# A change to a kernel

A Trainium2 kernel in Tile. Each change is traced through the code before it is run; then its result is given, and at the end why.

## The inputs

The reference program's inputs, by name, type and shape:

~~~text
L0_attn_x: float32 [1, 2048, 512]
L0_attn_w_qkv: float32 [1536, 512]
L0_attn_b_qkv: float32 [1536]
L0_attn_w_out: float32 [512, 512]
L0_attn_b_out: float32 [512]
L0_ffn_gate_W_packed: int32 [4096, 256]
L0_ffn_gate_scales: float32 [4096, 16]
L0_ffn_up_W_packed: int32 [4096, 256]
L0_ffn_up_scales: float32 [4096, 16]
L0_ffn_down_W_packed: int32 [512, 2048]
L0_ffn_down_scales: float32 [512, 128]
~~~

## The kernel

This version passes the check below. Lines that stand in the diff are not repeated here, as marked.

~~~python
# ... lines 1 to 6 stand in the diff
from concourse.masks import make_identity
from concourse._compat import with_exitstack
F32 = mybir.dt.float32
F32R = mybir.dt.float32r
F16 = mybir.dt.float16
U32 = mybir.dt.uint32
I32 = mybir.dt.int32
AF = mybir.ActivationFunctionType
ALU = mybir.AluOpType
AX = mybir.AxisListType
P = 128
S = 2048
D = 512
H = 16
HD = 32
NT = S // P
NB = S // 512
NC = 16
NQ = 4
EPS = 1e-5
# ... lines 27 to 36 stand in the diff
    PSUM = bass.MemoryType.PSUM
    def pool(stack, name, bufs=1, **kw):
        return stack.enter_context(tc.tile_pool(name=name, bufs=bufs, reuse_waits="tile", **kw))
    const = pool(ctx, "const")
    res = pool(ctx, "res")
    small = pool(ctx, "small", 2)
# ... lines 43 to 112 stand in the diff
                nc.vector.tensor_scalar(sgn, w, 12, 0x8000, ALU.logical_shift_left, ALU.bitwise_and)
                nc.vector.scalar_tensor_tensor(sgn, w, 24, sgn, ALU.logical_shift_left, ALU.bitwise_or)
                f16 = mag.bitcast(F16)
                v16 = val.rearrange("p n b -> p (n b)")
# ... lines 117 to 129 stand in the diff
                gu = psb.tile([P, 2, 512], F32, tag="b", name=f"gu_{nm}")
                xh, xl = xT[tb]
                for j, wt in enumerate((wg, wu)):
                    for k in range(4):
                        cols = slice((k // 2) * 256 + b * P, (k // 2) * 256 + (b + 1) * P)
                        mm3(
                            gu[:, j, :], wt[:, 0, k % 2, cols], wt[:, 1, k % 2, cols], xh[:, k, :], xl[:, k, :],
                            k == 0, k == 3,
                        )
                t1 = ap.tile([P, 512], F32, tag="t1", name=f"t1_{nm}")
                nc.scalar.activation(t1, gu[:, 0, :], AF.Square)
                nc.vector.scalar_tensor_tensor(t1, t1, 1.0 / GELU_B, gu[:, 0, :], ALU.add, ALU.mult)
                nc.scalar.activation(t1, t1, AF.Tanh, scale=GELU_A * GELU_B)
                t2 = ap.tile([P, 512], F32, tag="t2", name=f"t2_{nm}")
                nc.vector.scalar_tensor_tensor(t2, t1, 1.0, gu[:, 0, :], ALU.add, ALU.mult)
                nc.vector.tensor_tensor(t2, t2, gu[:, 1, :], ALU.mult)
                ih = ap.tile([P, 512], F32R, tag="ih", name=f"ih_{nm}")
                il = ap.tile([P, 512], F32R, tag="il", name=f"il_{nm}")
                nc.scalar.copy(ih, t2)
                nc.vector.tensor_tensor(il, t2, ih.bitcast(F32), ALU.subtract)
                return ih, il
            pos = {}
            def down(c, tb, b, wd, ih, il):
                for i in range(4):
                    t = 4 * tb + i
                    if b == 0:
                        pos[i] = bank(i, [P, 512], f"po_{phase}_{c}_{t}")
                    po = pos[i]
                    cols = bass.ts(i, P)
                    mm3(po, ih[:, cols], il[:, cols], wd[:, 0, b, :], wd[:, 1, b, :], b == 0, b == 1)
                    if b == 1:
# ... lines 161 to 187 stand in the diff
        with ExitStack() as st:
            qkp = pool(st, "qk")
# ... lines 190 to 205 stand in the diff
            nc.sync.dma_start(out=bv_sb, in_=bv.partition_broadcast(P))
            bo_sb = an.tile([P, D], F32, tag="avs", name="bo_sb")
            nc.sync.dma_start(out=bo_sb, in_=bo.partition_broadcast(P))
            def split(src, hi, lo):
# ... lines 210 to 220 stand in the diff
                    f = half_row(f"wv_{i}", F32).rearrange("p (k n) -> p k n", k=2)
# ... lines 222 to 259 stand in the diff
                nc.gpsimd.memset(m, 0.0)
                nc.gpsimd.affine_select(
                    out=m, in_=m, compare_op=ALU.is_ge, fill=MASKED, base=0, pattern=[[step, P]],
                    channel_multiplier=-step,
                )
                mr = qkp.tile([P, P], F32R, tag=f"mask_{nm}", name=f"maskr_{nm}")
# ... lines 266 to 350 stand in the diff
                    split(wf, w[:, 0], w[:, 1])
                    wo_of[j] = w
                w = wo_of[j]
                yield
# ... lines 355 to 416 stand in the diff
                if parts[0][0] == 0:
                    avs_of[0] = bank(2, [3 * HD, 512], f"av_{h}_{g}")
                av = avs_of[0]
                for n, (c, w, o) in enumerate(parts):
                    for b in range(2):
                        nc.tensor.matmul(
                            av[:, 512 - w :], lhsT=v[:, c, :], rhs=ph[:, b, o : o + w],
                            start=(c == 0 and b == 0), stop=(c == 4 * g + 3 and b == 1),
                        )
                if c == 4 * g + 3:
                    finish_block(h, g, av)
            def late():
# ... lines 429 to 468 stand in the diff
    L0_attn_b_qkv,
    L0_attn_w_out,
    L0_attn_b_out,
    L0_ffn_gate_W_packed,
    L0_ffn_gate_scales,
    L0_ffn_up_W_packed,
    L0_ffn_up_scales,
    L0_ffn_down_W_packed,
    L0_ffn_down_scales,
):
    import numpy as np
    import concourse.bacc as bacc
    from concourse.bass_utils import run_bass_kernel_spmd
    def rows(w):
        return np.asarray(w).reshape(NC, P, 2, 2, -1)
    def code_chunks(w):
        return rows(w).transpose(0, 4, 3, 2, 1).reshape(NC, P, 1, 512)
    def scale_chunks(s):
        return rows(s).transpose(0, 4, 3, 2, 1).reshape(NC, 8, 1, 512)
    down_codes = np.asarray(L0_ffn_down_W_packed).T.reshape(NC, P, 1, D)
    down_scales = np.asarray(L0_ffn_down_scales).T.reshape(NC, 8, 1, D)
    wqkv, bqkv = np.asarray(L0_attn_w_qkv), np.asarray(L0_attn_b_qkv)
    layout = {
        "x": np.asarray(L0_attn_x).reshape(S, D),
        "codes": np.concatenate(
            [code_chunks(L0_ffn_gate_W_packed), code_chunks(L0_ffn_up_W_packed), down_codes], axis=2
        ),
        "scales": np.concatenate(
            [scale_chunks(L0_ffn_gate_scales), scale_chunks(L0_ffn_up_scales), down_scales], axis=2
        ),
        "wqk": wqkv[: 2 * D].reshape(2, NQ, P, 2, P, 2).transpose(1, 4, 3, 5, 0, 2).reshape(NQ, P, 4, 2 * P),
        "bqk": bqkv[: 2 * D].reshape(2, NQ, P).transpose(2, 1, 0),
        "wv": wqkv[2 * D :].reshape(D, 2, P, 2).transpose(2, 1, 3, 0).reshape(P, 4, D),
        "bv": bqkv[2 * D :],
        "wo": np.asarray(L0_attn_w_out).T.reshape(NQ, P, D),
        "bo": np.asarray(L0_attn_b_out),
    }
    nc = bacc.Bacc("TRN2", target_bir_lowering=False, num_devices=1)
    arrays, t = {}, {}
    for name, a in layout.items():
        a = np.ascontiguousarray(a)
        arrays[f"in_{name}"] = a
        t[name] = nc.dram_tensor(f"in_{name}", a.shape, mybir.dt.from_np(a.dtype), kind="ExternalInput").ap()
    out = nc.dram_tensor("out_0", (S, D), F32, kind="ExternalOutput").ap()
    with tile.TileContext(nc, schedule_with_timeline_sim=True) as tc:
        macaron_kernel(
            tc, t["x"], t["codes"], t["scales"], t["wqk"], t["bqk"], t["wv"], t["bv"], t["wo"], t["bo"], out,
        )
    r = run_bass_kernel_spmd(nc, [arrays], core_ids=[0])
    return r.results[0]["out_0"].reshape(1, S, D)
~~~

## The check

Each version is built for the chip and then run in the instruction-level simulator with its race detector on. The run must end, and the outputs must be finite and agree with the reference within bounds. A version can fail by a data race, a semaphore race, a deadlock, NaN or inf, wrong values, a read of memory that it has not written, or a refusal by the build. The simulator fills memory that was never written with NaN and refuses most reads of bytes that still belong to an earlier tile. Tile gives a tile its slot at its first write; tiles of one tag take their slots in the order in which the code first writes them, while other ready work may be reordered; a deadlock over slots is found when the kernel is built.

## Change 1, to the kernel above

~~~diff
--- before.py
+++ after.py
@@ -1,6 +1,5 @@
-import itertools
 import math
-from contextlib import ExitStack
+from contextlib import ExitStack, nullcontext
 import concourse.bass as bass
 import concourse.tile as tile
 from concourse import mybir
@@ -27,10 +26,20 @@
 MASKED = -1e30
 GELU_A = 0.7978845608028654
 GELU_B = 0.044715
+OUTS = 1200
+SPRI = 0
+RPRI = 0
 PF_BUFS = 4
-LAG = 3
-HI = "AAAD"
-LO = "PDPP"
+LAG = 5
+SLACK_NS = 1000000
+TWICE = 0
+LATE0 = 2
+XN = 4
+NVEC = (0,)
+POOL_LO = 2
+LATE1 = 3000
+LATE_AT = 2000
+LEAD = 0
 @with_exitstack
 def macaron_kernel(ctx: ExitStack, tc: tile.TileContext, x, codes, scales, wqk, bqk, wv, bv, wo, bo, out):
     nc = tc.nc
@@ -43,70 +52,91 @@
     psb = pool(ctx, "psb", 2, space=PSUM)
     psm = pool(ctx, "psm", space=PSUM)
     def bank(i, shape, name):
-        tag = ("m", "m", "av", "misc")[i]
-        return psm.tile(shape, F32, tag=tag, name=name, bufs=2 if i < 2 else 1)
+        tag = "av" if i == 2 else "m"
+        return psm.tile(shape, F32, tag=tag, name=name, bufs=1 if i == 2 else 3)
     big = pool(ctx, "big")
     def xt_tile(tb, part, name):
-        tag = "ph" if part == 0 or tb == 0 else ("o", "low", "rb")[tb - 1]
-        return big.tile([P, 4, 512], F32R, tag=tag, name=name, bufs=5 if tag == "ph" else 1)
+        return big.tile([P, 4, 512], F32R, tag="ph", name=name, bufs=8)
+    def spare(name, dtype):
+        return big.tile([P, 2, 1024], dtype, tag="ex", name=name, bufs=2)
     xs = []
-    for t in range(NT):
-        xt = res.tile([P, D], F32, tag=f"x{t}", name=f"x{t}")
-        nc.sync.dma_start(out=xt, in_=x[t * P : (t + 1) * P, :])
-        xs.append(xt)
+    def load_x(n):
+        for t in range(len(xs), n):
+            xt = res.tile([P, D], F32, tag=f"x{t}", name=f"x{t}")
+            nc.sync.dma_start(out=xt, in_=x[t * P : (t + 1) * P, :])
+            xs.append(xt)
+    load_x(2)
     ident = const.tile([P, P], F32, tag="ident", name="ident")
     make_identity(nc, ident)
     ident_r = const.tile([P, P], F32R, tag="ident_r", name="ident_r")
     nc.vector.tensor_copy(ident_r, ident)
     eps = const.tile([P, 1], F32, tag="eps", name="eps")
     nc.gpsimd.memset(eps, EPS)
+    warm = const.tile([P, 1], F32, tag="warm", name="warm")
+    nc.scalar.activation(warm, eps, AF.Sqrt)
     def mm3(ps, lh, ll, rh, rl, first, last):
         nc.tensor.matmul(ps, lhsT=lh, rhs=rh, start=first, stop=False)
         nc.tensor.matmul(ps, lhsT=lh, rhs=rl, start=False, stop=False)
         nc.tensor.matmul(ps, lhsT=ll, rhs=rh, start=False, stop=last)
-    def norm_transposed(phase, tb):
+    def norm_transposed(phase, tb, row_tile, spread=False, early=False):
         nm = f"{phase}_{tb}"
         mv = small.tile([P, 4, 2], F32, tag="mv", name=f"mv_{nm}")
+        rstd = small.tile([P, 4], F32, tag="rstd", name=f"rstd_{nm}")
+        def root(i, n):
+            nc.scalar.activation(rstd[:, i : i + n], mv[:, i : i + n, 1], AF.Sqrt, bias=eps)
+            nc.vector.reciprocal(rstd[:, i : i + n], rstd[:, i : i + n])
         for i in range(4):
             st = small.tile([P, 6], F32, tag="st", name=f"st_{nm}_{i}")
             nc.vector.bn_stats(out=st, in_=xs[4 * tb + i])
-            nc.vector.bn_aggr(out=mv[:, i, :], in_=st)
-        rstd = small.tile([P, 4], F32, tag="rstd", name=f"rstd_{nm}")
-        nc.scalar.activation(rstd, mv[:, :, 1], AF.Sqrt, bias=eps)
-        nc.vector.reciprocal(rstd, rstd)
+            stats = nc.vector.bn_aggr(out=mv[:, i, :], in_=st)
+            if early:
+                root(i, 1)
+        if not early:
+            root(0, 4)
+        if spread:
+            neg = small.tile([P, 4], F32, tag="neg", name=f"neg_{nm}")
+            nc.vector.tensor_scalar(neg, mv[:, :, 0], -1.0, None, ALU.mult)
         xh = xt_tile(tb, 0, f"xh_{nm}")
         xl = xt_tile(tb, 1, f"xl_{nm}")
         for i in range(4):
-            xn = small.tile([P, D], F32, tag="xn", name=f"xn_{nm}_{i}")
-            nc.vector.tensor_scalar(
-                xn, xs[4 * tb + i], mv[:, i, 0:1], rstd[:, i : i + 1], ALU.subtract, ALU.mult
-            )
+            xn = row_tile(f"xn_{nm}_{i}")
+            if spread:
+                nc.scalar.activation(xn, xs[4 * tb + i], AF.Identity, bias=neg[:, i : i + 1])
+                nc.scalar.mul(xn, xn, rstd[:, i : i + 1])
+            else:
+                nc.vector.tensor_scalar(
+                    xn, xs[4 * tb + i], mv[:, i, 0:1], rstd[:, i : i + 1], ALU.subtract, ALU.mult
+                )
             xnv = xn.rearrange("t (jc p b) -> t jc b p", jc=2, b=2)
             pt = bank(i, [P, 4, P], f"pt_{nm}_{i}")
             for k in range(4):
                 nc.tensor.transpose(pt[:, k, :], xnv[:, k // 2, k % 2, :], ident)
             cols = bass.ts(i, P)
             nc.scalar.copy(xh[:, :, cols], pt)
-            nc.vector.tensor_tensor(xl[:, :, cols], pt, xh[:, :, cols].bitcast(F32), ALU.subtract)
-        return xh, xl
-    def ffn(phase, finish):
+            lo = nc.gpsimd if spread else nc.vector
+            lo.tensor_tensor(xl[:, :, cols], pt, xh[:, :, cols].bitcast(F32), ALU.subtract)
+        return xh, xl, stats.ins
+    def ffn(phase, blocks, finish):
         with ExitStack() as st:
-            wp = pool(st, f"w{phase}", 2)
             dq = pool(st, f"dq{phase}", 2)
+            wp = pool(st, f"w{phase}", 1)
             ap = pool(st, f"act{phase}", 3)
+            def row_tile(name):
+                return ap.tile([P, 512], F32, tag="xn", name=name, bufs=2)
+            wd_of = {}
             def load_codes(m, c):
                 nm = f"{phase}_{m}_{c}"
-                pk = dq.tile([P, 512], I32, tag="pk", name=f"pk_{nm}", bufs=3)
+                pk = dq.tile([P, 512], I32, tag="pk", name=f"pk_{nm}")
                 nc.sync.dma_start(out=pk, in_=codes[c, :, m, :])
-                sc = dq.tile([P, 512], F32, tag="sc", name=f"sc_{nm}", bufs=3)
+                sc = dq.tile([P, 512], F32, tag="sc", name=f"sc_{nm}")
                 nc.sync.dma_start(out=sc, in_=scales[c, :, m, :].unsqueeze(1).to_broadcast([8, 16, 512]))
                 return pk, sc
             def dequant(m, c, pk, sc):
                 nm = f"{phase}_{m}_{c}"
                 w = pk.bitcast(U32)
-                mag = dq.tile([P, 512], U32, tag="mag", name=f"mag_{nm}", bufs=1)
-                sgn = dq.tile([P, 512], U32, tag="sgn", name=f"sgn_{nm}", bufs=1)
-                val = dq.tile([P, 512, 2], F16, tag="val", name=f"val_{nm}", bufs=1)
+                mag = dq.tile([P, 512], U32, tag="mag", name=f"mag_{nm}")
+                sgn = dq.tile([P, 512], U32, tag="sgn", name=f"sgn_{nm}")
+                val = dq.tile([P, 512, 2], F16, tag="val", name=f"val_{nm}")
                 nc.vector.tensor_scalar(mag, w, 9, 0x0E00, ALU.logical_shift_left, ALU.bitwise_and)
                 nc.vector.scalar_tensor_tensor(mag, w, 21, mag, ALU.logical_shift_left, ALU.bitwise_or)
                 nc.vector.tensor_scalar(mag, mag, 0x0E000E00, 0x40004000, ALU.bitwise_and, ALU.bitwise_or)
@@ -117,13 +147,21 @@
                 nc.vector.tensor_scalar(v16, f16, 2.0, -4.0, ALU.mult, ALU.add)
                 nc.vector.tensor_tensor(v16, f16, v16, ALU.min)
                 v32 = v16.bitcast(U32)
-                nc.vector.scalar_tensor_tensor(v32, sgn, 0x80008000, v32, ALU.bitwise_and, ALU.bitwise_or)
+                last[0] = nc.vector.scalar_tensor_tensor(
+                    v32, sgn, 0x80008000, v32, ALU.bitwise_and, ALU.bitwise_or
+                ).ins
                 wf = dq.tile([P, 2, 512], F32, tag="wf", name=f"wf_{nm}")
+                end = nc.gpsimd if c == 0 and m > 0 else nc.vector
                 for b in range(2):
                     nc.vector.scalar_tensor_tensor(wf[:, b, :], val[:, :, b], 0.25, sc, ALU.mult, ALU.mult)
-                wt = wp.tile([P, 2, 2, 512], F32R, tag=f"w{m}", name=f"w_{nm}")
+                if m < 2 and c % 2 == 0:
+                    wt = spare(f"w_{nm}", F32R).rearrange("p i (b n) -> p i b n", b=2)
+                else:
+                    wt = wp.tile([P, 2, 2, 512], F32R, tag=f"w{m}", name=f"w_{nm}", bufs=1 + m // 2)
                 nc.scalar.copy(wt[:, 0], wf)
-                nc.vector.tensor_tensor(wt[:, 1], wf, wt[:, 0].bitcast(F32), ALU.subtract)
+                end.tensor_tensor(wt[:, 1], wf, wt[:, 0].bitcast(F32), ALU.subtract)
+                if m == 2:
+                    wd_of[c] = wt
                 return wt
             def gate_up(c, tb, b, wg, wu):
                 nm = f"{phase}_{c}_{tb}_{b}"
@@ -161,27 +199,47 @@
                         nc.vector.scalar_tensor_tensor(xs[t], po, 0.25, xs[t], ALU.mult, ALU.add)
                         if c == NC - 1:
                             finish(t)
-            cd = [load_codes(m, 0) for m in range(3)]
-            ws = [dequant(m, 0, *cd[m]) for m in range(3)]
+            last = [None]
+            def in_order():
+                return tc.issue_after(last[0]) if last[0] is not None else nullcontext()
+            def norm(n, tb):
+                xh, xl, last[0] = norm_transposed(f"f{phase}", tb, row_tile, spread=True, early=n == 0)
+                xT[tb] = xh, xl
+            load_x(4)
+            cd = []
+            for m, n in enumerate((4, 8, NT)):
+                cd.append(load_codes(m, 0))
+                load_x(n)
             xT = {}
+            norm(0, blocks[0])
+            ws = [dequant(0, 0, *cd[0])]
+            with in_order():
+                ws.append(dequant(1, 0, *cd[1]))
             pending = []
             for c in range(NC):
                 nxt = []
-                for tb in range(NB):
-                    if c == 0:
-                        xT[tb] = norm_transposed(f"f{phase}", tb)
+                for n, tb in enumerate(blocks):
                     for b in range(2):
-                        pending.append((c, tb, b, ws[2], *gate_up(c, tb, b, ws[0], ws[1])))
+                        pending.append((c, tb, b, gate_up(c, tb, b, ws[0], ws[1])))
                         if len(pending) > 2:
-                            down(*pending.pop(0))
-                    if c + 1 < NC and tb < 3:
-                        nxt.append(dequant(tb, c + 1, *load_codes(tb, c + 1)))
+                            p = pending.pop(0)
+                            down(*p[:3], wd_of[p[0]], *p[3])
+                        if c == 0 and b == 0 and n + 1 < NB:
+                            with in_order():
+                                norm(n + 1, blocks[n + 1])
+                    if c == 0 and n == 0:
+                        with in_order():
+                            dequant(2, 0, *cd[2])
+                    if c + 1 < NC and len(nxt) < 3 and (c > 0 or n > 0):
+                        with in_order() if c == 0 else nullcontext():
+                            nxt.append(dequant(len(nxt), c + 1, *load_codes(len(nxt), c + 1)))
                 ws = nxt
             for p in pending:
-                down(*p)
+                down(*p[:3], wd_of[p[0]], *p[3])
     qd = tc.dram_tile([2, H, HD, S], F32, name="qd")
     kd = tc.dram_tile([2, H, HD, S], F32, name="kd")
     vd = tc.dram_tile([H, P, NT, 2 * HD], F32, name="vd")
+    od = tc.dram_tile([NQ, NB, 2, P, 512], F32, name="od")
     dd = tc.dram_tile([NQ, NB, 4, 512], F32, name="dd")
     rd = tc.dram_tile([NQ, NB, 4, 512], F32, name="rd")
     def attention():
@@ -190,16 +248,29 @@
             pp = pool(st, "pp")
             an = pool(st, "an", 2)
             KR = 3 * HD
-            NQK = 3
-            q_t = [qkp.tile([P, S], F32R, tag=f"q{i}", name=f"q{i}") for i in range(NQK)]
-            k_t = [qkp.tile([P, S], F32R, tag=f"k{i}", name=f"k{i}") for i in range(NQK)]
-            v_t = [qkp.tile([P, NT, 3 * HD], F32R, tag=f"v{i}", name=f"v{i}") for i in range(2)]
+            NQK = 2
+            q_t, k_t, v_t = [], [], []
+            for i in range(NQK):
+                q_t.append(qkp.tile([P, S], F32R, tag=f"q{i}", name=f"q{i}"))
+                k_t.append(qkp.tile([P, S], F32R, tag=f"k{i}", name=f"k{i}"))
+                v_t.append(qkp.tile([P, NT, 3 * HD], F32R, tag=f"v{i}", name=f"v{i}"))
             def half_row(name, dtype=F32R):
                 return pp.tile([P, 1024], dtype, tag="pf", name=name, bufs=PF_BUFS)
             def pair(name, dtype=F32R):
                 return an.tile([P, 2, 512], dtype, tag="pair", name=name)
             def single(name):
                 return an.tile([P, 512], F32, tag="single", name=name)
+            load_ns = {"A": 0.0, "D": 0.0, "P": 0.0}
+            engines = {"A": nc.scalar, "D": nc.vector, "P": nc.gpsimd}
+            def charge(e, ns):
+                load_ns[e] += ns
+                top = max(load_ns.values())
+                for k in load_ns:
+                    load_ns[k] = max(load_ns[k], top - SLACK_NS)
+            def pick(names, costs):
+                _, e, ns = min((load_ns[e] + ns, e, ns) for e, ns in zip(names, costs))
+                charge(e, ns)
+                return engines[e]
             bqk_sb = an.tile([P, NQ, 2], F32, tag="bqk", name="bqk_sb", bufs=1)
             nc.sync.dma_start(out=bqk_sb, in_=bqk)
             bv_sb = an.tile([P, D], F32, tag="avs", name="bv_sb")
@@ -210,11 +281,12 @@
                 nc.scalar.copy(hi, src)
                 nc.vector.tensor_tensor(lo, src, hi.bitcast(F32), ALU.subtract)
             def load_wqk(j):
-                f = half_row(f"wqk_{j}", F32)
-                nc.sync.dma_start(out=f, in_=wqk[j].rearrange("p k n -> p (k n)"))
-                hi, lo = half_row(f"wqkh_{j}"), half_row(f"wqkl_{j}")
-                split(f, hi, lo)
-                return [t.rearrange("p (k n) -> p k n", k=4) for t in (hi, lo)]
+                hi, lo = (an.tile([P, 4, 2 * P], F32R, tag=f"wqk{i}", name=f"wqk{i}_{j}", bufs=1) for i in range(2))
+                for k in range(0, 4, 2):
+                    f = single(f"wqk_{j}_{k}").rearrange("p (k n) -> p k n", k=2)
+                    nc.sync.dma_start(out=f, in_=wqk[j, :, k : k + 2])
+                    split(f, hi[:, k : k + 2], lo[:, k : k + 2])
+                return hi, lo
             def load_wv():
                 hi, lo = (t[NQK - 1].rearrange("p (k n) -> p k n", k=4) for t in (q_t, k_t))
                 for i in range(2):
@@ -222,38 +294,42 @@
                     nc.sync.dma_start(out=f, in_=wv[:, 2 * i : 2 * i + 2])
                     split(f, hi[:, 2 * i : 2 * i + 2], lo[:, 2 * i : 2 * i + 2])
                 return hi, lo
-            def values_of(t, xh, xl, wvh, wvl, pv):
-                cols = bass.ts(t % 4, P)
-                for k in range(4):
-                    mm3(pv, xh[:, k, cols], xl[:, k, cols], wvh[:, k], wvl[:, k], k == 0, k == 3)
-                v32 = single(f"v32_{t}")
-                nc.vector.tensor_tensor(v32, pv, bv_sb, ALU.add)
-                v32h = v32.rearrange("p (h d) -> p h d", h=H)
-                vhl = pair(f"vhl_{t}").rearrange("p a n -> p (a n)").rearrange("p (h c d) -> p h c d", h=H, c=2)
-                nc.scalar.copy(vhl[:, :, 0, :], v32h)
-                nc.gpsimd.tensor_tensor(vhl[:, :, 1, :], v32h, vhl[:, :, 0, :].bitcast(F32), ALU.subtract)
-                nc.sync.dma_start(
-                    out=vd[:, :, t, :].rearrange("h p d -> p h d"),
-                    in_=vhl.bitcast(F32).rearrange("p h c d -> p h (c d)"),
-                )
-            def queries_keys(j, tb, w_hl, xh, xl):
+            def values(t, xh, xl, wvh, wvl):
+                pv = psb.tile([P, 2, 512], F32, tag="b", name=f"pv_{t}")
+                vhl = spare(f"vhl_{t}", F32R).rearrange("p n (h c d) -> p n h c d", h=H, c=2)
+                for n in range(2):
+                    cols = bass.ts((t + n) % 4, P)
+                    for k in range(4):
+                        mm3(pv[:, n], xh[:, k, cols], xl[:, k, cols], wvh[:, k], wvl[:, k], k == 0, k == 3)
+                    v32 = single(f"v32_{t + n}")
+                    nc.vector.tensor_tensor(v32, pv[:, n], bv_sb, ALU.add)
+                    v32h = v32.rearrange("p (h d) -> p h d", h=H)
+                    nc.scalar.copy(vhl[:, n, :, 0], v32h)
+                    nc.gpsimd.tensor_tensor(vhl[:, n, :, 1], v32h, vhl[:, n, :, 0].bitcast(F32), ALU.subtract)
+                    nc.sync.dma_start(
+                        out=vd[:, :, t + n, :].rearrange("h p d -> p h d"),
+                        in_=vhl[:, n].bitcast(F32).rearrange("p h c d -> p h (c d)"),
+                    )
+            def queries_keys(j, tb, w_hl):
                 wh, wl = w_hl
-                pq = psb.tile([P, 2, 512], F32, tag="b", name=f"pq_{j}_{tb}")
+                xh, xl = xT[tb]
+                ps = psb.tile([P, 2, 512], F32, tag="b", name=f"pq_{j}_{tb}")
                 for w, dst in ((0, qd), (1, kd)):
                     cols = bass.ts(w, P)
                     for k in range(4):
-                        mm3(pq[:, w], wh[:, k, cols], wl[:, k, cols], xh[:, k, :], xl[:, k, :], k == 0, k == 3)
+                        mm3(ps[:, w], wh[:, k, cols], wl[:, k, cols], xh[:, k, :], xl[:, k, :], k == 0, k == 3)
                     hl = pair(f"qhl_{j}_{w}_{tb}")
                     bias = bqk_sb[:, j, w : w + 1]
-                    nc.scalar.activation(hl[:, 0], pq[:, w], AF.Identity, bias=bias)
+                    nc.scalar.activation(hl[:, 0], ps[:, w], AF.Identity, bias=bias)
                     nc.vector.scalar_tensor_tensor(
-                        hl[:, 1], pq[:, w], bias, hl[:, 0].bitcast(F32), ALU.add, ALU.subtract
+                        hl[:, 1], ps[:, w], bias, hl[:, 0].bitcast(F32), ALU.add, ALU.subtract
                     )
-                    for c in range(2):
-                        nc.sync.dma_start(
-                            out=dst[c, 4 * j : 4 * j + 4, :, bass.ts(tb, 512)].rearrange("a d n -> (a d) n"),
-                            in_=hl[:, c].bitcast(F32),
-                        )
+                    charge("A", 571)
+                    charge("D", 663)
+                    nc.sync.dma_start(
+                        out=dst[:, 4 * j : 4 * j + 4, :, bass.ts(tb, 512)].rearrange("c a d n -> (a d) c n"),
+                        in_=hl.bitcast(F32),
+                    )
             masks = []
             for nm, step in (("qk", -1), ("kq", 1)):
                 m = single(f"mask_{nm}")[:, :P]
@@ -266,85 +342,63 @@
                 nc.vector.tensor_copy(mr, m)
                 masks.append(mr)
             mask_qk, mask_kq = masks
-            wvh, wvl = load_wv()
-            w_hl = load_wqk(0)
-            xT = []
-            for tb in range(NB):
-                xh, xl = norm_transposed("a", tb)
-                xT.append((xh, xl))
-                for i in range(0, 4, 2):
-                    t = 4 * tb + i
-                    pv = psb.tile([P, 2, 512], F32, tag="b", name=f"pv_{t}")
-                    for n in range(2):
-                        nc.gpsimd.tensor_tensor(xs[t + n], xs[t + n], bo_sb, ALU.add)
-                        values_of(t + n, xh, xl, wvh, wvl, pv[:, n])
-                queries_keys(0, tb, w_hl, xh, xl)
-            ones = single("ones")
-            nc.gpsimd.memset(ones, 1.0)
-            for t in k_t:
-                for c in range(4):
-                    nc.vector.tensor_copy(t[KR : KR + 2, bass.ts(c, 512)], ones[KR : KR + 2, :])
-            for t in v_t:
-                nc.vector.tensor_copy(t[:, :, 2 * HD :], ones.rearrange("p (a b) -> p a b", b=HD))
-            def load(h):
+            def load(h, g):
                 q, k = q_t[h % NQK], k_t[h % NQK]
-                for n, c in enumerate((0, 0, 1)):
-                    nc.sync.dma_start(out=q[HD * n : HD * (n + 1), :].bitcast(F32), in_=qd[c, h])
-                for n, c in enumerate((0, 1, 0)):
-                    nc.sync.dma_start(out=k[HD * n : HD * (n + 1), :].bitcast(F32), in_=kd[c, h])
+                cols = bass.ts(g, 512)
+                for t, d, one, two in ((k, kd, 2 * HD, 0), (q, qd, 0, HD)):
+                    nc.sync.dma_start(out=t[two : two + 2 * HD, cols].bitcast(F32), in_=d[:, h, :, cols])
+                    nc.sync.dma_start(out=t[one : one + HD, cols].bitcast(F32), in_=d[0, h, :, cols])
             def load_v(h):
                 nc.sync.dma_start(out=v_t[h % 2][:, :, 0 : 2 * HD].bitcast(F32), in_=vd[h])
-            def maxima(h):
+            def maxima(h, blocks):
                 q, k = q_t[h % NQK], k_t[h % NQK]
-                for g in range(NB):
+                for g in blocks:
                     parts = an.tile([P, 4, g + 1], F32, tag="parts", name=f"parts_{h}_{g}", padded_shape=[P, 4, 4])
-                    for i in range(4):
+                    for b, i in [(b, i) for b in reversed(range(g + 1)) for i in range(4)]:
                         qt = 4 * g + i
-                        n = (qt + 1) * P
-                        for kk in range(0, n, 512):
-                            w = min(512, n - kk)
-                            last = kk + w == n
-                            ps = bank(0, [P, 512], f"pm_{h}_{qt}_{kk}")
-                            nc.tensor.matmul(
-                                ps[:, :w], lhsT=q[0:KR, bass.ts(qt, P)], rhs=k[0:KR, kk : kk + w],
-                                start=True, stop=not last,
-                            )
-                            if last:
-                                nc.tensor.matmul(ps[:, w - P : w], lhsT=ident_r, rhs=mask_qk, start=False, stop=True)
-                            b = kk // 512
-                            nc.vector.tensor_reduce(parts[:, i, b : b + 1], ps[:, :w], AX.X, ALU.max)
-                            if i == 3 and last:
-                                nmax = an.tile([P, 4], F32, tag="nmax", name=f"nmax_{h}_{g}")
-                                nc.vector.tensor_reduce(nmax, parts, AX.X, ALU.max, negate=True)
-                                nm = an.tile([P, 4, 2], F32R, tag="nm", name=f"nm_{h}_{g}")
-                                nc.vector.tensor_copy(nm[:, :, 0], nmax)
-                                nc.vector.tensor_tensor(nm[:, :, 1], nmax, nm[:, :, 0].bitcast(F32), ALU.subtract)
-                                row = bank(3, [2, 512], f"row_{h}_{g}")
-                                for a in range(4):
-                                    nc.tensor.matmul(
-                                        row[:, bass.ts(a, P)], lhsT=nm[:, a, :], rhs=ident_r, start=True, stop=True
-                                    )
-                                nc.scalar.copy(q[KR : KR + 2, bass.ts(g, 512)], row)
-                            yield
-            state, wo_of, outs = [], {}, []
+                        last = b == g
+                        w = (i + 1) * P if last else 512
+                        kk = 512 * b
+                        ps = bank(0, [P, 512], f"pm_{h}_{qt}_{kk}")
+                        nc.tensor.matmul(
+                            ps[:, :w], lhsT=q[0:KR, bass.ts(qt, P)], rhs=k[0:KR, kk : kk + w],
+                            start=True, stop=not last,
+                        )
+                        if last:
+                            nc.tensor.matmul(ps[:, w - P : w], lhsT=ident_r, rhs=mask_qk, start=False, stop=True)
+                        charge("D", 70 + 1.042 * w)
+                        nc.vector.tensor_reduce(parts[:, i, b : b + 1], ps[:, :w], AX.X, ALU.max)
+                        yield w
+                    nmax = an.tile([P, 4], F32, tag="nmax", name=f"nmax_{h}_{g}")
+                    nc.vector.tensor_reduce(nmax, parts, AX.X, ALU.max, negate=True)
+                    nm = an.tile([P, 2, 4], F32R, tag="nm", name=f"nm_{h}_{g}")
+                    nc.vector.tensor_copy(nm[:, 0, :], nmax)
+                    nc.vector.tensor_tensor(nm[:, 1, :], nmax, nm[:, 0, :].bitcast(F32), ALU.subtract)
+                    charge("D", 230)
+                    rows.append((q, g, nm, f"{h}_{g}"))
+            rows = []
+            def max_row():
+                q, g, nm, name = rows.pop(0)
+                with tc.high_priority(offset=RPRI) if RPRI else nullcontext():
+                    row = bank(0, [8, P], f"row_{name}")
+                    nc.tensor.matmul(row, lhsT=nm.rearrange("p c a -> p (c a)"), rhs=ident_r, start=True, stop=True)
+                    rowc = an.tile([8, P], F32R, tag="rowc", name=f"rowc_{name}")
+                    nc.scalar.copy(rowc, row)
+                    charge("A", 160)
+                    nc.sync.dma_start(out=q[KR : KR + 2, bass.ts(g, 512)].bitcast(F32), in_=rowc.bitcast(F32))
+            wo_of, outs = {}, []
             def finish_block(h, g, av):
                 j, a = h // 4, h % 4
                 rows = slice(HD * a, HD * (a + 1))
-                if not state:
-                    state.extend(big.tile([P, S], F32, tag=t, name=t) for t in ("o", "low"))
-                o, low = state
-                cols = bass.ts(g, 512)
                 avs = an.tile([3 * HD, 512], F32, tag="avs", name=f"avs_{h}_{g}")
                 nc.scalar.copy(avs, av)
-                nc.sync.dma_start(out=o[rows, cols], in_=avs[0:HD, :])
-                nc.sync.dma_start(out=low[rows, cols], in_=avs[HD : 2 * HD, :])
+                charge("A", 478)
+                nc.sync.dma_start(out=od[j, g, :, rows, :], in_=avs[0 : 2 * HD, :])
                 nc.sync.dma_start(out=dd[j, g, a], in_=avs[2 * HD : 2 * HD + 1, :])
                 if a == 3:
                     outs.append(project_out(j, g))
             def project_out(j, g):
-                o, low = state
-                cols = bass.ts(g, 512)
-                if g == 0:
+                if j not in wo_of:
                     wf = single(f"wof_{j}")
                     nc.sync.dma_start(out=wf, in_=wo[j])
                     w = an.tile([P, 2, 512], F32R, tag="wo", name=f"wo_{j}", bufs=1)
@@ -355,62 +409,75 @@
                 den = an.tile([P, 16], F32, tag="den", name=f"den_{j}_{g}")
                 flat = lambda t: t[j, g].rearrange("a (p f) -> (a p) f", f=16)
                 nc.sync.dma_start(out=den, in_=flat(dd))
+                parts = pair(f"ov_{j}_{g}", F32)
+                nc.sync.dma_start(out=parts, in_=od[j, g].rearrange("c p n -> p c n"))
                 yield
                 yield
                 nc.vector.reciprocal(den, den)
                 nc.sync.dma_start(out=flat(rd), in_=den)
                 rb = single(f"rb_{j}_{g}")
-                for a in range(4):
-                    nc.sync.dma_start(out=rb[HD * a : HD * (a + 1), :], in_=rd[j, g, a].partition_broadcast(HD))
+                nc.sync.dma_start(out=rb, in_=rd[j, g].unsqueeze(1).to_broadcast([4, HD, 512]))
                 yield
                 yield
-                nc.gpsimd.tensor_tensor(o[:, cols], o[:, cols], low[:, cols], ALU.add)
-                nc.gpsimd.tensor_tensor(o[:, cols], o[:, cols], rb, ALU.mult)
+                o = single(f"o_{j}_{g}")
+                pick("PD", [1225, 602]).tensor_tensor(o, parts[:, 0], parts[:, 1], ALU.add)
+                pick("PD", [1225, 602]).tensor_tensor(o, o, rb, ALU.mult)
                 ohl = pair(f"ohl_{j}_{g}")
-                nc.scalar.copy(ohl[:, 0], o[:, cols])
-                nc.gpsimd.tensor_tensor(ohl[:, 1], o[:, cols], ohl[:, 0].bitcast(F32), ALU.subtract)
+                nc.scalar.copy(ohl[:, 0], o)
+                charge("A", 520)
+                pick("PD", [1225, 602]).tensor_tensor(ohl[:, 1], o, ohl[:, 0].bitcast(F32), ALU.subtract)
                 yield
-                for i in range(4):
-                    t = 4 * g + i
-                    po = bank(3, [P, 512], f"pp_{j}_{t}")
-                    c = bass.ts(i, P)
-                    mm3(po, ohl[:, 0, c], ohl[:, 1, c], w[:, 0], w[:, 1], True, True)
-                    nc.vector.tensor_tensor(xs[t], po, xs[t], ALU.add)
+                for i in range(0, 4, 2):
+                    po = psb.tile([P, 2, 512], F32, tag="b", name=f"pp_{j}_{g}_{i}")
+                    for n in range(2):
+                        c = bass.ts(i + n, P)
+                        mm3(po[:, n], ohl[:, 0, c], ohl[:, 1, c], w[:, 0], w[:, 1], True, True)
+                    for n in range(2):
+                        t = 4 * g + i + n
+                        nc.vector.tensor_tensor(xs[t], po[:, n], xs[t], ALU.add)
+                        charge("D", 602)
                     yield
-            count = [0, 0]
-            def engine(pattern, which):
-                count[which] += 1
-                return pattern[count[which] % len(pattern)]
-            def attend(h):
+            def attend(h, blocks):
                 q, k, v = q_t[h % NQK], k_t[h % NQK], v_t[h % 2]
-                for g in range(NB):
+                for g in blocks:
                     units = [[(c, 512, 0), (c + 1, 512, 512)] for c in range(0, 4 * g, 2)]
                     units += [[(4 * g, 512, 0), (4 * g + 1, 384, 512)], [(4 * g + 2, 256, 0), (4 * g + 3, 128, 256)]]
                     for parts in units:
                         c0 = parts[0][0]
                         n = parts[1][1] + parts[1][2]
-                        ps = psb.tile([P, 1024], F32, tag="b", name=f"ps_{h}_{g}_{c0}")
-                        for c, w, o in parts:
-                            nc.tensor.matmul(
-                                ps[:, o : o + w], lhsT=k[0 : KR + 2, bass.ts(c, P)],
-                                rhs=q[0 : KR + 2, (g + 1) * 512 - w : (g + 1) * 512],
-                                start=True, stop=(c < 4 * g),
-                            )
-                            if c >= 4 * g:
-                                nc.tensor.matmul(ps[:, o : o + P], lhsT=ident_r, rhs=mask_kq, start=False, stop=True)
-                        pf = half_row(f"pf_{h}_{g}_{c0}", F32)
-                        nc.scalar.activation(pf[:, :n], ps[:, :n], AF.Exp, scale=1.0 / math.sqrt(HD))
-                        ph = big.tile([P, 2, 1024], F32R, tag="ph", name=f"ph_{h}_{g}_{c0}", bufs=5)
-                        if engine(HI, 0) == "A":
-                            nc.scalar.copy(ph[:, 0, :n], pf[:, :n])
-                        else:
-                            nc.vector.tensor_copy(ph[:, 0, :n], pf[:, :n])
-                        lo = nc.vector if engine(LO, 1) == "D" else nc.gpsimd
-                        lo.tensor_tensor(ph[:, 1, :n], pf[:, :n], ph[:, 0, :n].bitcast(F32), ALU.subtract)
+                        with tc.high_priority(offset=SPRI) if SPRI else nullcontext():
+                            ps = psb.tile([P, 1024], F32, tag="b", name=f"ps_{h}_{g}_{c0}")
+                            for c, w, o in parts:
+                                nc.tensor.matmul(
+                                    ps[:, o : o + w], lhsT=k[0 : KR + 2, bass.ts(c, P)],
+                                    rhs=q[0 : KR + 2, (g + 1) * 512 - w : (g + 1) * 512],
+                                    start=True, stop=(c < 4 * g),
+                                )
+                                if c >= 4 * g:
+                                    nc.tensor.matmul(ps[:, o : o + P], lhsT=ident_r, rhs=mask_kq, start=False, stop=True)
+                            pf = half_row(f"pf_{h}_{g}_{c0}", F32)
+                            nc.scalar.activation(pf[:, :n], ps[:, :n], AF.Exp, scale=1.0 / math.sqrt(HD))
+                            if xT:
+                                ph = spare(f"ph_{h}_{g}_{c0}", F32R)
+                            else:
+                                ph = big.tile([P, 2, 1024], F32R, tag="ph", name=f"ph_{h}_{g}_{c0}", bufs=8)
+                            charge("A", 51 + 0.833 * n)
+                            hi = pick("AD", [93 + 0.833 * n, 70 + 0.52 * n])
+                            if hi is nc.scalar:
+                                if TWICE:
+                                    nc.scalar.activation(ph[:, 0, :n], ps[:, :n], AF.Exp, scale=1.0 / math.sqrt(HD))
+                                else:
+                                    nc.scalar.copy(ph[:, 0, :n], pf[:, :n])
+                            else:
+                                nc.vector.tensor_copy(ph[:, 0, :n], pf[:, :n])
+                            lo = pick("DP", [68 + 1.042 * n, 2.25 * n])
+                            lo.tensor_tensor(ph[:, 1, :n], pf[:, :n], ph[:, 0, :n].bitcast(F32), ALU.subtract)
                         pending.append((h, g, v, parts, ph))
                         while len(pending) > LAG:
                             weigh(*pending.pop(0))
-                        yield
+                        yield n
+                    if h and h + 2 < H:
+                        load(h + 2, g)
             pending = []
             avs_of = {}
             def weigh(h, g, v, parts, ph):
@@ -429,40 +496,85 @@
                 for j in range(1, NQ):
                     w_hl = load_wqk(j)
                     for tb in range(NB):
-                        queries_keys(j, tb, w_hl, *xT[tb])
+                        queries_keys(j, tb, w_hl)
                         yield
+                xT.clear()
             def step(it, n=1):
                 for _ in range(n):
                     next(it, None)
-            load(0)
-            load(1)
+            up, down = range(NB), range(NB - 1, -1, -1)
+            ones = single("ones")
+            nc.gpsimd.memset(ones, 1.0)
+            for t in v_t:
+                nc.vector.tensor_copy(t[:, :, 2 * HD :], ones.rearrange("p (a b) -> p a b", b=HD))
+            def key_ones(h):
+                for c in range(4):
+                    nc.vector.tensor_copy(k_t[h][KR : KR + 2, bass.ts(c, 512)], ones[KR : KR + 2, :])
+            key_ones(0)
+            wvh, wvl = load_wv()
+            w_hl = load_wqk(0)
+            ahead = maxima(0, up)
+            xT = []
+            for tb in range(NB):
+                xh, xl, _ = norm_transposed("a", tb, lambda name: half_row(name, F32)[:, :D])
+                xT.append((xh, xl))
+                queries_keys(0, tb, w_hl)
+                load(0, tb)
+                for i in range(0, 4, 2):
+                    for n in range(2):
+                        t = 4 * tb + i + n
+                        nc.gpsimd.tensor_tensor(xs[t], xs[t], bo_sb, ALU.add)
+                    values(4 * tb + i, xh, xl, wvh, wvl)
+                    for _ in range(2):
+                        step(ahead, tb)
+                        if rows:
+                            max_row()
+            key_ones(1)
             load_v(0)
+            for g in down:
+                load(1, g)
             rest = late()
-            for n, _ in enumerate(maxima(0)):
-                if n % 3 == 2:
+            for n, _ in enumerate(ahead):
+                if n % 2 == 0 and n < 2 * LATE0:
                     step(rest)
-            step(rest, 100)
+                if rows:
+                    max_row()
+            max_row()
+            cols = {"late": LATE_AT, "outs": 0}
+            done = 0
             for h in range(H):
-                if h + 2 < H:
-                    load(h + 2)
-                ahead = maxima(h + 1) if h + 1 < H else iter(())
-                for n, _ in enumerate(attend(h)):
+                ahead = maxima(h + 1, down) if h + 1 < H else iter(())
+                start, ahead_done = done, LEAD
+                for n, w in enumerate(attend(h, down if h else up)):
+                    done += w
                     if n == LAG and h + 1 < H:
                         load_v(h + 1)
-                    step(ahead, 2)
-                    for _ in range(2):
-                        if outs and next(outs[0], 0) == 0:
+                    if rows:
+                        max_row()
+                    while ahead_done < done - start:
+                        ahead_done += next(ahead, 1 << 20)
+                    if outs and cols["outs"] <= done:
+                        cols["outs"] = done + OUTS
+                        if next(outs[0], 0) == 0:
                             outs.pop(0)
+                    if cols["late"] <= done:
+                        cols["late"] += LATE1
+                        step(rest)
+                if h == 0:
+                    for g in down:
+                        load(2, g)
                 step(ahead, 100)
+                while rows:
+                    max_row()
             for p in pending:
                 weigh(*p)
             for o in outs:
                 step(o, 100)
     def store(t):
         nc.sync.dma_start(out=out[t * P : (t + 1) * P, :], in_=xs[t])
-    ffn(1, lambda t: None)
+    ffn(1, range(NB), lambda t: None)
     attention()
-    ffn(2, store)
+    ffn(2, range(NB - 1, -1, -1), store)
 def kernel(
     L0_attn_x,
     L0_attn_w_qkv,
~~~

### Trace

1. The hunks, in the diff's order.
 - Imports: `itertools` goes, `nullcontext` comes.
 - Constants: `LAG` 3 to 5, `SLACK_NS`, `LATE0`, `LATE_AT`, `LATE1`, `OUTS`. `HI` and `LO` go.
 - PSUM `bank`: tags `m` (3) and `av` (1). `big`: tag `ph` with 8 slots, new tag `ex` with 2.
 - `xs` loads are staged by `load_x`. A `warm` activation is added.
 - `norm_transposed`: arguments `spread`, `early`, `row_tile`. With `spread`, the rows go through ScalarE and the low part goes through `nc.gpsimd`.
 - `ffn`: buffer counts, `spare` for even-chunk gate/up weights, `wd_of`, a GpSimd ending in `dequant`, `in_order`, block order.
 - Attention: two q/k tiles, merged DMAs, `od` in DRAM in place of `o` and `low`, `maxima` by block, `max_row` through SBUF and a DMA, `pick` and `charge`, new interleaving.
 - Calls: block order for `ffn(2, ...)` is reversed.

2. PSUM space. `psb` tag `b` is `[P, 2, 512]` F32, which is 4096 bytes or 2 banks, times 2 slots: 4 banks. `m` has 3 and `av` has 1. The total is 8, exactly the 8 banks of a partition. This closes.

3. SBUF in attention, per partition in bytes.
 - x 16·2048 = 32768; ident and ident_r 1024; eps and warm 64; small 256.
 - `big` is 10·8192 = 81920.
 - q and k 4·8192 = 32768; v 2·6144 = 12288; masks 1024; `pf` 4·4096 = 16384.
 - `an`: bqk 32, avs 4096, wqk 8192, single 4096, pair 8192, parts 128, nmax 64, nm 64, rowc 1024, wo 4096, den 128, which is 30112.
 - Sum: 208608 against about 208 KiB. It fits with about 4,200 left.
 FFN: dq 28 KiB, wp 8+8+16 = 32 KiB, ap 24+4 = 28 KiB, on top of about 113 KiB. That is about 201 KiB and fits.

4. `norm_transposed`, the operands of each engine. First trip: `ffn(1, ...)` runs `norm(0, blocks[0])`, which calls `norm_transposed(f"f{phase}", tb, row_tile, spread=True, early=n == 0)`. `mv` is filled by `bn_aggr` for i, then `root(i, 1)` reads `mv[:, i:i+1, 1]`; the bytes exist. `neg` is written before ScalarE uses it as a bias. `xn = (x - mean)`, then `nc.scalar.mul(xn, xn, rstd[:, i : i + 1])`: the same value as the old tensor_scalar up to rounding.
 Then `pt = bank(i, [P, 4, P], ...)`. `bank` returns `psm.tile(...)`, and `psm = pool(ctx, "psm", space=PSUM)`. So `pt` is one PSUM bank, as it must be, because `nc.tensor.transpose(pt[:, k, :], ...)` writes it.

5. Question: who reads `pt`? `nc.scalar.copy(xh[:, :, cols], pt)` is legal. The next lines are `lo = nc.gpsimd if spread else nc.vector` and `lo.tensor_tensor(xl[:, :, cols], pt, xh[:, :, cols].bitcast(F32), ALU.subtract)`. With `spread=True`, the engine is GpSimd and its first input is `pt`, in PSUM. Could the value be in SBUF by then? No copy of `pt` to SBUF other than `xh` is made, and the operand named is `pt` itself. Could Tile reroute it? The engine is chosen by name through `nc.gpsimd`, not `nc.any`, so nothing picks another. The Trainium skill's PSUM page says GpSimd has no PSUM port and that any GpSimd op with a PSUM operand fails the compiler back end's verifier. All 16 row tiles of each FFN phase take this path. Only attention, with the default `spread=False`, keeps VectorE.

6. The other new GpSimd uses. `end = nc.gpsimd if c == 0 and m > 0 else nc.vector` reads `wf` and `wt`, both SBUF. In `attend`, `pick("DP", ...)` works on `pf` and `ph`, both SBUF. In `project_out`, it works on `parts`, `rb`, `o`, `ohl`, all SBUF. In `values`, GpSimd reads `v32h` and `vhl`, SBUF. These close; the PSUM reads `pv[:, n]`, `po[:, n]` and the maxima stay on VectorE.

7. FFN weights. Is `wd_of[0]` present at the first `down`? Pending holds (tb0,b0), (tb0,b1), and the third append is at n=1, b=0. `dequant(2, 0, *cd[2])` runs at the end of n=0, so it is. Middle trip c=1: `nxt` fills at n=0,1,2 with chunk 2; gate/up take the `ex` slots last read by chunk 0, already issued. `w2` has 2 slots; chunk 2's down weights come at n=2, after chunk 0's last `down` at n=0. Last trip c=7 loads nothing. This closes.

8. Score operands. `load` puts k rows 0–63 = hi, lo and rows 64–95 = hi; q rows 0–31 = hi and rows 32–95 = hi, lo. The products are hi·hi, lo·hi, hi·lo, as before. `max_row` writes rows 96–97 from `nm` ordered (c a), so `[8, 128]` flattens to 2 rows of 512. The values agree.

9. Does `maxima(0, up)` run ahead of its loads? Steps are 0, 4, 8, 12 for tb = 0..3, each done after `load(0, tb)`, so block g−1 is read when blocks up to g are loaded. The remaining 16 run after the loop, and the row appended on exhaustion is taken by the trailing `max_row()`. This closes.

10. Is `late` finished in time? Two steps come first, then one per 3000 columns from 2000. A head has 17408 columns. Head 4 is loaded in `attend(2)`; by 34816 columns about 11 more steps have run, past the 4 that j=1 needs and up to `xT.clear()`. This closes.

11. Slots of `single`: `ones` stays live until `key_ones(1)`, while `wqk_0_*` and `v32_*` pass through the same tag of 2. With slots drawn from a free pool, the second slot turns over and nothing waits on `ones`. If slots were taken in strict rotation this would be a cycle; the printed code does not show that, so it stays a small doubt.

12. Weighing. The GpSimd read of `pt` in step 5 is on the first path of `ffn(1, ...)`, holds on every schedule, and needs no timing. The doubt of step 11 is only possible. The forecast is a refusal by the build, for a GpSimd `tensor_tensor` with a PSUM operand.

Verdict before the run: the build refuses it (chance of passing: 3 in 100).

### Result

The version was refused by the build.

~~~text
ValueError: I-180 (InstTensorTensor): ins[0], tensor 'pt_f1_0_0_174', is in PSUM, which the Pool engine (nc.gpsimd) cannot read or write, and the compiler refuses it. Issue this instruction on nc.vector or nc.scalar, or give it a tensor in SBUF
  line 575, in macaron_kernel: ffn(1, range(NB), lambda t: None)
  line 214, in ffn: norm(0, blocks[0])
  line 206, in norm: xh, xl, last[0] = norm_transposed(f"f{phase}", tb, row_tile, spread=True, early=n == 0)
  line 117, in norm_transposed: lo.tensor_tensor(xl[:, :, cols], pt, xh[:, :, cols].bitcast(F32), ALU.subtract)
~~~

## Trying a fix

Step 5 found this fault. The message's `ins[0]`, `pt_f1_0_0_174`, is `pt` in the first trip of `norm(0, blocks[0])`, and line 117 is the `lo.tensor_tensor` with `lo` set to `nc.gpsimd`. The subtraction needs an engine that reads PSUM; VectorE needs no staging tile.

~~~diff
--- before.py
+++ after.py
@@ -114,6 +114,5 @@
             cols = bass.ts(i, P)
             nc.scalar.copy(xh[:, :, cols], pt)
-            lo = nc.gpsimd if spread else nc.vector
-            lo.tensor_tensor(xl[:, :, cols], pt, xh[:, :, cols].bitcast(F32), ALU.subtract)
+            nc.vector.tensor_tensor(xl[:, :, cols], pt, xh[:, :, cols].bitcast(F32), ALU.subtract)
         return xh, xl, stats.ins
     def ffn(phase, blocks, finish):
~~~

VectorE may read `pt`, so the refusal goes in both FFN phases, and no space is added. The subtraction now gets an edge from `in_order`, but that edge comes from an instruction traced earlier, so it likely closes no cycle. The printed GpSimd operands elsewhere are in SBUF. What remains is a second fault that the refusal hid, such as slots of `single` around `ones` or the narrow SBUF total. A pass is more likely than not. Chance of passing: 77 in 100.

The patched version passed the check.

The run confirms the cause of the try; the pass was on the check, not on a chip. The patch cures the fault for the check and gives up the GpSimd share of the low part, while the ScalarE row work stays. Staging `pt` in SBUF would keep that share. The forecast's "now gets an edge from `in_order`" does not hold for block 0, because the first call, `norm(0, blocks[0])`, stands outside any `with in_order()`.

## Why change 1 failed

The rule that decides the case is that GpSimd can neither read nor write PSUM; it stands both in the message and in the Trainium skill's PSUM page. In the kernel before the change, the subtraction was `nc.vector.tensor_tensor`, on an engine that may read PSUM, so the row tiles of both FFN phases met the rule.

On a chip. The build refuses this version, so no program exists and nothing reaches a chip.

The trace in hindsight. Step 5 decided it and holds. One detail of step 7 is false: it calls c=7 the last trip, but `NC = 16`, so c=7 still loads chunk 8 and the trip that loads nothing is c=15. The slot argument of step 7 does not depend on it, and it has no part in the failure. The attention sum recounts to 208608 bytes against about 208 KiB, the columns per head to 17408, and the `ahead` steps to 0, 4, 8 and 12. Step 11 rested on a guess about how slots are taken. The patched version keeps `single`, `ones` and `key_ones(1)` as they were and builds, so that doubt is settled for the build. Its pass also agrees with the space, weight-slot and load-order closures of steps 2, 3, 7 and 9.

To carry over. When a change moves a compute instruction to `nc.gpsimd`, trace each operand, the output included, back to the pool that made it, on every branch that selects the engine; a tile written by a TensorE transpose or matmul is in PSUM and must go to VectorE or ScalarE, or be copied to SBUF first.
